# A change to a kernel

A Trainium2 kernel in raw Bass for eight cores. Each change is traced through the code before it is run; then its result is given, and at the end why.

## The inputs

From the reference program:

~~~python
kernel_name = 'mk_cond_resid_d2_seqx_r4_aa43ab'
_drawn_inputs = setup_inputs
def setup_inputs(seed: int=0):
    np.random.seed(seed)
    _w = jnp.asarray
    def _rec_inputs():
        import jax
        import jax.numpy as jnp
        _rk = jax.random.key(seed)
        x = -0.000125 + 0.9999 * jax.random.normal(jax.random.fold_in(_rk, 1), (4, 512, 256), jnp.float32)
        _lenS = 512 - jax.random.randint(jax.random.fold_in(_rk, 7), (4,), 0, max(1, 512 // 4) + 1, jnp.int32)
        _lenS2 = 512 - jax.random.randint(jax.random.fold_in(_rk, 8), (4,), 0, max(1, 512 // 4) + 1, jnp.int32)
        cond_1024 = -0.00493535 + 1.00056 * jax.random.normal(jax.random.fold_in(_rk, 11), (4, 256), jnp.float32)
        return (x, cond_1024)
    x, cond_1024 = _rec_inputs()
    def _L0_cond_setup():
        import jax, jax.numpy as jnp
        import numpy as np
        N, T, D, H = (64, 128, 256, 256)
        key = jax.random.key(seed)
        k1, k2, k3, k4 = jax.random.split(key, 4)
        x = jax.random.normal(k1, (N, T, D), dtype=jnp.float32)
        h0 = jax.random.normal(k2, (N, H), dtype=jnp.float32)
        Wx = jax.random.normal(k3, (D, H), dtype=jnp.float32) / jnp.sqrt(jnp.float32(D))
        Wh = jax.random.normal(k4, (H, H), dtype=jnp.float32) / jnp.sqrt(jnp.float32(H))
        b = jnp.zeros((H,), dtype=jnp.float32)
        return {'x': x, 'h0': h0, 'Wx': Wx, 'Wh': Wh, 'b': b}
    _L0_cond_all = _L0_cond_setup()
    _L0_cond_in = {k: v for k, v in _L0_cond_all.items() if k in ('Wx', 'Wh', 'b')}
    del _L0_cond_all
    def _L1_cond_setup():
        import jax, jax.numpy as jnp
        import numpy as np
        LATENT = 256
        key = jax.random.key(seed)
        k1, k2, k3, k4 = jax.random.split(key, 4)
        B, T, D = (64, 128, LATENT)
        h_t = jax.random.normal(k1, (B, D), dtype=jnp.float32)
        z = jax.random.normal(k2, (B, T, D), dtype=jnp.float32)
        bound = 1.0 / np.sqrt(2 * D)
        W = jax.random.uniform(k3, (D, 2 * D), minval=-bound, maxval=bound, dtype=jnp.float32)
        b = jax.random.uniform(k4, (D,), minval=-bound, maxval=bound, dtype=jnp.float32)
        alpha = jnp.full((D,), 0.1, dtype=jnp.float32)
        return {'h_t': h_t, 'z': z, 'W': W, 'b': b, 'alpha': alpha}
    _L1_cond_all = _L1_cond_setup()
    _L1_cond_in = {k: v for k, v in _L1_cond_all.items() if k in ('W', 'b', 'alpha')}
    del _L1_cond_all
    return {'x': x, 'cond_1024': cond_1024, 'L0_cond_Wx': _L0_cond_in['Wx'], 'L0_cond_Wh': _L0_cond_in['Wh'], 'L0_cond_b': _L0_cond_in['b'], 'L1_cond_W': _L1_cond_in['W'], 'L1_cond_b': _L1_cond_in['b'], 'L1_cond_alpha': _L1_cond_in['alpha']}
def setup_inputs(seed=0):
    import zlib
    import numpy as np
    out = dict(_drawn_inputs(seed))
    spreads = {'L0_cond_b': (0.0, 0.1), 'L1_cond_alpha': (0.10000000149011612, 0.6)}
    factors = {'L1_cond_b': 22.538}
    for name, (base, spread) in spreads.items():
        noise = np.random.default_rng([zlib.crc32(name.encode()), seed]).standard_normal(out[name].shape)
        drawn = base * np.exp(spread * noise) if base else spread * noise
        out[name] = jnp.asarray(drawn.astype(out[name].dtype))
    for name, factor in factors.items():
        out[name] = (out[name] * factor).astype(out[name].dtype)
    return out
~~~

## The kernel

This version passes the check below. Parts that the changes do not touch are left out, as marked.

~~~python
import numpy as np
import concourse.bass as bass
from concourse import mybir
from contextlib import ExitStack
BATCH, TIME, D = 4, 512, 256
CORES = 8
P = 128
TILE = 64
NC = D // P
CHUNKS = 64
STEPS = TIME // CHUNKS
AHEAD = 3
LAG = 2
FULL = 4
SWEEPS = 5
STEPS1 = STEPS * SWEEPS
LAST = STEPS1 - STEPS
BEGUN = FULL + LAG - 1
SLOPE_STEPS = 6
VECTORS = 4 * NC
AGREE = 2.0 ** -17
STORE_ENDS = 2, 4, 6, 7, 8
BANK = 512
FILL = 384
DMA_INC = 16
LOADS = (("vectors", "x5", "x6", "wx0"), ("x7", "wx1"), ("x0", "wh0", "wh1"), ("x1", "x2", "x3", "x4"), ("w1z0", "w1z1"), ("w1h0", "w1h1"))
def width(piece):
    return VECTORS if piece == "vectors" else NC * CHUNKS if piece[0] == "x" else NC * P
def two_recurrences(nc, loads, out):
    fp32 = mybir.dt.float32
    ALU = mybir.AluOpType
    ACT = mybir.ActivationFunctionType
    ctx = ExitStack()
    with ctx:
        def sb(name, shape, dtype=fp32):
            return ctx.enter_context(nc.sbuf_tensor(name, shape, dtype))
        def pb(name, banks=1):
            return ctx.enter_context(nc.psum_tensor(name, [P, BANK] if banks == 1 else [P, banks, BANK], fp32))
        def sem(name):
            return ctx.enter_context(nc.semaphore(name))
# ... lines 41 to 47 left out
        def halves_of(piece):
            return pieces[piece].rearrange("p (c r) -> p c r", c=NC)
        x_cols = [halves_of(f"x{k}") for k in range(STEPS)]
        wx_sb, wh_sb, w1z_sb, w1h_sb = ([halves_of(f"{name}{o}") for o in range(NC)] for name in ("wx", "wh", "w1z", "w1h"))
        bias0_cols, bias1_cols, alpha_cols, cond_cols = (pieces["vectors"][:, i * NC:(i + 1) * NC] for i in range(4))
# ... lines 53 to 55 left out
        leak = sb("leak", [P, NC])
        leak_steps = sb("leak_steps", [P, NC])
        xw = sb("xw", [P, STEPS, NC, CHUNKS])
        h0 = [sb(f"h0_{i}", [P, NC, CHUNKS + 1]) for i in range(2)]
        h1 = [sb(f"h1_{i}", [P, NC, CHUNKS]) for i in range(2)]
        early1 = [sb(f"early1_{i}", [P, NC, CHUNKS]) for i in range(FULL)]
# ... lines 62 to 67 left out
        gate = sb("gate", [P, 2, NC, CHUNKS])
        gated = sb("gated", [P, 2, NC, CHUNKS])
        squares = sb("squares", [P, 2, NC, CHUNKS])
        slopes = sb("slopes", [P, NC, CHUNKS])
        early_squares = [sb(f"early_squares_{u}", [P, NC, CHUNKS]) for u in range(FULL)]
        partly = sb("partly", [P, NC, CHUNKS])
        sloped = sb("sloped", [P, NC, CHUNKS])
        moves = sb("moves", [P, NC, CHUNKS])
# ... lines 76 to 80 left out
        acc0 = [pb(f"acc0_{i}") for i in range(2)]
        acc1 = [pb(f"acc1_{i}", NC) for i in range(2)]
        mixed = pb("mixed", NC)
        count = mixed[:, 1, :]
        def state0(t):
            return h0[t % 2][:, :, 1:CHUNKS + 1] if t % STEPS == STEPS - 1 else h0[t % 2][:, :, 0:CHUNKS]
        def state1(u):
            if u < FULL - 1:
                return early1[u + 1]
            return ends1 if u % STEPS == STEPS - 1 else h1[u % 2]
        def starts1(u):
            return early1[0] if u < STEPS else before1
        def square_place(u):
            return early_squares[u + 1][:, :, :] if u < FULL - 1 else squares[:, u % 2]
        def sum0(t):
            return acc0[t % 2][:, 0:NC * CHUNKS]
        x_banks = {6: acc0[0], 7: acc0[1], 0: acc1[1][:, 0, :], 1: acc1[1][:, 1, :], 2: acc1[0][:, 0, :], 3: acc1[1][:, 0, :], 4: acc1[0][:, 0, :]}
        def x_product(k):
            if k == 5:
                return mixed[:, :, 0:CHUNKS]
            return x_banks[k][:, 0:NC * CHUNKS].rearrange("p (o r) -> p o r", o=NC)
        loaded = [sem(f"part_{i}_loaded") for i in range(len(LOADS))]
        idle_ready = sem("idle_ready")
        cleared = sem("cleared")
        begun = sem("begun")
        leak_made = sem("leak_made")
        x_multiplied = sem("x_multiplied")
        xw_ready = sem("xw_ready")
        half0_ready = sem("half0_ready")
        fed0 = sem("fed0")
        h0_fed = sem("h0_fed")
        h0_known = sem("h0_known")
        summed0 = sem("summed0")
        z_ready = sem("z_ready")
        summed_z = sem("summed_z")
        summed1 = sem("summed1")
        gate_ready = sem("gate_ready")
        gated_ready = sem("gated_ready")
        mixed_ready = sem("mixed_ready")
        h1_ready = sem("h1_ready")
        h1_known = sem("h1_known")
        h1_last = sem("h1_last")
        squared = sem("squared")
        early_squared = sem("early_squared")
        bias1_spread = sem("bias1_spread")
        slope_steps = sem("slope_steps")
        early_slopes = sem("early_slopes")
        z_kept = sem("z_kept")
        z_copied = sem("z_copied")
        out_added = sem("out_added")
# ... lines 131 to 140 left out
        def if_again(engine):
            return engine.If(engine.value_load(again[0:1, 0:1]) != 0)
        def gates(u):
            return NC * (u + 2)
        def states1(u):
            return NC * (u - FULL + 2)
        def known0(t):
            return t - BEGUN + 1
        @block.sync
        def _(sp):
            for i in range(len(LOADS)):
                sp.dma_start(parts[i][:, :], loads[i]).then_inc(loaded[i], DMA_INC)
            for begin, end in zip((0,) + STORE_ENDS, STORE_ENDS):
                sp.wait_ge(out_added, end)
                sp.dma_start(out[:, begin:end], out_cols[:, begin:end]).then_inc(stored, DMA_INC)
            sp.wait_ge(told, 1)
            with if_again(sp):
                sp.sem_inc(sp_knows, 1)
                sp.wait_ge(finished, 1)
                sp.dma_start(out, out_cols[:, :, :, :]).then_inc(stored, DMA_INC)
                sp.wait_ge(stored, (len(STORE_ENDS) + 1) * DMA_INC)
            sp.wait_ge(stored, len(STORE_ENDS) * DMA_INC)
        @block.gpsimd
        def _(pool):
            pool.memset(ones[:, :], 1.0).then_inc(cleared, 1)
            def add_z(u):
                nc.gpsimd.tensor_tensor(z[u % 2][:, :, :], x_cols[u % STEPS], state0(u), ALU.add).then_inc(z_ready, 1)
            def next_starts():
                nc.gpsimd.tensor_copy(before1[:, :, 1:CHUNKS], ends1[:, :, 0:CHUNKS - 1])
                nc.gpsimd.tensor_copy(h1[1][:, :, 0], cond_cols)
                nc.gpsimd.tensor_copy(h1[1][:, :, 1:CHUNKS], ends1[:, :, 0:CHUNKS - 1]).then_inc(h1_ready, NC)
            def keep_starts0():
                return nc.gpsimd.tensor_copy(before0[:, :, :], h0[1][:, :, 0:CHUNKS])
            pool.wait_ge(told, 1)
            with if_again(pool):
                pool.wait_ge(sp_knows, 1)
                pool.wait_ge(h0_known, known0(STEPS1 - 2 + LAG))
                pool.sem_inc(h0_known, -known0(STEPS1 - 2 + LAG))
                pool.sem_inc(h1_last, -NC * SWEEPS)
                keep_starts0().then_inc(act_told, 1)
                pool.wait_ge(h0_known, 1)
                pool.sem_inc(h0_known, -1)
                pool.wait_ge(seeded1, 1)
                add_z(STEPS1 + 1)
                next_starts()
                pool.wait_ge(stored, len(STORE_ENDS) * DMA_INC)
                with pool.Fori(0, CHUNKS):
                    with if_again(pool):
                        for u in range(STEPS):
                            pool.wait_ge(h0_known, u + 1)
                            nc.gpsimd.tensor_tensor(out_cols[:, u, :, :], z[u % 2][:, :, :], (ends1 if u == STEPS - 1 else h1[u % 2])[:, :, :], ALU.add).then_inc(z_copied, 1)
                            if u == STEPS - 3:
                                nc.gpsimd.tensor_tensor(apart[:, 0], before0[:, :, 1:CHUNKS], h0[1][:, :, 1:CHUNKS], ALU.subtract).then_inc(checked, 1)
                                pool.wait_ge(checked, 1)
                                keep_starts0()
                            pool.wait_ge(z_copied, u + 1)
                            add_z(u + 2)
                        nc.gpsimd.tensor_tensor(apart[:, 1], before1[:, :, 1:CHUNKS], ends1[:, :, 0:CHUNKS - 1], ALU.subtract).then_inc(checked, 1)
                        pool.sem_inc(h0_known, -STEPS)
                        pool.sem_inc(z_copied, -STEPS)
                        pool.sem_inc(h1_last, -NC)
                        pool.wait_ge(pool_told, 1)
                        pool.sem_inc(pool_told, -1)
                        next_starts()
                pool.sem_inc(finished, 1)
        @block.tensor
        def _(pe):
            def product(out, rows, w, c, o, start=False):
                for j in range(P // TILE):
                    last = nc.tensor.matmul(out[TILE * j:TILE * (j + 1)], w[o][:, c, TILE * j:TILE * (j + 1)], rows,
                                            start=start, stop=False, skip_group_check=True)
                return last
            def whole_product(out, rows, w, c, o):
                return nc.tensor.matmul(out, w[o][:, c, :], rows, start=False, stop=False, skip_group_check=True)
            def multiply_x_half(k, o, start):
                for c in range(NC):
                    last = product(x_product(k)[:, o, :], x_cols[k][:, c, :], wx_sb, c, o, start=c == 0 and start)
                return last
            def multiply_x(k):
                multiply_x_half(k, 0, True)
                multiply_x_half(k, 1, False).then_inc(x_multiplied, 1)
            def recur0(t, halves=None, multiply=product):
                for c in range(NC):
                    if halves is not None:
                        pe.wait_ge(half0_ready, halves + c + 1)
                    for o in range(NC):
                        done = multiply(sum0(t)[:, o * CHUNKS:(o + 1) * CHUNKS], h0[(t - 1) % 2][:, c, 0:CHUNKS], wh_sb, c, o)
                    done.then_inc(summed0, 1)
            def multiply_z(u, alone=False, multiply=product):
                for o in range(NC):
                    for c in range(NC):
                        if alone:
                            done = multiply(acc1[u % 2][:, o, 0:CHUNKS], z[u % 2][:, c, :], w1z_sb, c, o, start=c == 0)
                        else:
                            done = multiply(acc1[u % 2][:, o, 0:CHUNKS], z[u % 2][:, c, :], w1z_sb, c, o)
                    if alone:
                        done.then_inc(summed_z, 1)
            def recur1(u, halves, multiply=product):
                for c in range(NC):
                    pe.wait_ge(h1_ready, halves + c + 1)
                    for o in range(NC):
                        done = multiply(acc1[u % 2][:, o, 0:CHUNKS], h1[(u - 1) % 2][:, c, :], w1h_sb, c, o)
                        if c == NC - 1:
                            done.then_inc(summed1, 1)
            def full_step(u, fed, multiplied, states, multiply=product):
                recur1(u, states, multiply)
                pe.wait_ge(h0_fed, fed)
                recur0(u + LAG, None, multiply)
                pe.wait_ge(z_ready, multiplied)
                multiply_z(u + 1, False, multiply)
            def full_steps(steps, multiply=product):
                for i in range(steps):
                    full_step(i, i + 1, i + 1, NC * i, multiply)
                pe.sem_inc(h0_fed, -steps)
                pe.sem_inc(z_ready, -steps)
                pe.sem_inc(h1_ready, -NC * steps)
            def count_agreed():
                pe.wait_ge(compared, 2)
                for layer in range(2):
                    done = nc.tensor.matmul(count[0:1, 0:1], agreed[:, layer:layer + 1], ones[:, :], start=layer == 0, stop=layer == 1)
                done.then_inc(counted, 1)
                pe.sem_inc(compared, -2)
            def fill(bank):
                nc.tensor.matmul(bank[:, 0:FILL], idle[:, 0:P], idle[:, :], start=True, stop=True, skip_group_check=True)
# ... lines 265 to 272 left out
                fill(acc1[1][:, o, :])
            fill(acc1[0][:, 0, :])
            pe.wait_ge(loaded[0], DMA_INC)
            multiply_x_half(6, 0, True)
            multiply_x_half(5, 0, True).then_inc(x_multiplied, 1)
            pe.wait_ge(loaded[1], DMA_INC)
            multiply_x_half(6, 1, False).then_inc(x_multiplied, 1)
            multiply_x_half(5, 1, True).then_inc(x_multiplied, 1)
            multiply_x(7)
            pe.wait_ge(loaded[2], DMA_INC)
            pe.wait_ge(fed0, 1)
            recur0(-2, 0)
            multiply_x(0)
            pe.wait_ge(fed0, 2)
            recur0(-1, NC)
            pe.wait_ge(loaded[3], DMA_INC)
            multiply_x(1)
            pe.wait_ge(h0_fed, 1)
            recur0(0)
            multiply_x(2)
            pe.wait_ge(loaded[4], DMA_INC)
            pe.wait_ge(loaded[5], DMA_INC)
            for t in range(1, BEGUN + 1):
                if t in (3, 4):
                    pe.wait_ge(xw_ready, t + 4)
                pe.wait_ge(z_ready, t)
                multiply_z(t - 2, alone=True)
                if t in (2, 3):
                    pe.wait_ge(gate_ready, gates(t - 3))
                    multiply_x(t + 1)
                pe.wait_ge(h0_fed, t + 1)
                recur0(t)
            pe.wait_ge(z_ready, FULL + 2)
            multiply_z(FULL)
            for u in range(FULL, STEPS1):
                full_step(u, u + LAG + 1, u + 3, NC * (u - FULL))
            count_agreed()
            pe.wait_ge(told, 1)
            with if_again(pe):
                pe.sem_inc(h0_fed, -(STEPS1 + LAG))
                pe.sem_inc(z_ready, -(STEPS1 + 2))
                pe.sem_inc(h1_ready, -NC * (STEPS1 - FULL))
                with pe.Fori(0, CHUNKS):
                    with if_again(pe):
# ... lines 317 to 322 left out
        def _(act):
            def seed0(t):
                return nc.scalar.activation(sum0(t), xw[:, t % STEPS, :, :].rearrange("p c r -> p (c r)"), ACT.Copy)
            def step0(t, n):
                if t % STEPS == STEPS - 1:
                    nc.scalar.activation(h0[t % 2][:, :, 0], cond_cols, ACT.Copy)
                act.wait_ge(summed0, n)
                return nc.scalar.activation(state0(t), sum0(t).rearrange("p (c r) -> p c r", c=NC), ACT.Tanh)
            def step0_halves(t, sums):
                for c in range(NC):
                    if t == -AHEAD:
                        act.wait_ge(x_multiplied, 1 + 2 * c)
                        tanh = nc.scalar.activation(state0(t)[:, c, :], sums[c], ACT.Tanh, bias=bias0_cols[:, c:c + 1])
                    else:
                        act.wait_ge(summed0, NC * (t + AHEAD))
                        tanh = nc.scalar.activation(state0(t)[:, c, :], sums[c], ACT.Tanh)
                    if t < -1:
                        tanh.then_inc(half0_ready, 1)
                    elif c == NC - 1:
                        tanh.then_inc(h0_fed, 1)
            def open_gate(u, c, biased=False):
                sums = acc1[u % 2][:, c, 0:CHUNKS]
                if biased:
                    opened = nc.scalar.activation(gate[:, u % 2, c, :], sums, ACT.Sigmoid, bias=bias1_cols[:, c:c + 1])
                else:
                    opened = nc.scalar.activation(gate[:, u % 2, c, :], sums, ACT.Sigmoid)
                opened.then_inc(gate_ready, 1)
            def square(u):
                if u == -1:
                    to, state = early_squares[0][:, :, 0:CHUNKS - 1], early1[0][:, :, 1:CHUNKS]
                else:
                    to, state = square_place(u), state1(u)[:, :, :]
                nc.scalar.activation(to, state, ACT.Square).then_inc(early_squared if u < FULL - 1 else squared, 1)
            def early_tanh1(u):
                for c in range(NC):
                    act.wait_ge(mixed_ready, gates(u - 1) + c + 1)
                    if u == -1:
                        tanh = nc.scalar.activation(early1[0][:, c, 1:CHUNKS], mixed[:, c, 0:CHUNKS - 1], ACT.Tanh)
                    else:
                        tanh = nc.scalar.activation(state1(u)[:, c, :], mixed[:, c, 0:CHUNKS], ACT.Tanh)
                    tanh.then_inc(h1_ready if u == FULL - 1 else h1_known, 1)
            def seed1(u):
                nc.scalar.activation(acc1[u % 2][:, :, 0:CHUNKS], bias1[:, :, :], ACT.Copy)
            act.wait_ge(cleared, 1)
            nc.scalar.activation(begun_signal[:, :], ones[:, :], ACT.Sigmoid)
            act.wait_ge(loaded[0], DMA_INC)
            step0_halves(-3, [mixed[:, c, 0:CHUNKS] for c in range(NC)])
            act.wait_ge(xw_ready, 1)
            seed0(-2).then_inc(fed0, 1)
            act.wait_ge(xw_ready, 3)
            seed0(-1).then_inc(fed0, 1)
            step0_halves(-2, [sum0(-2)[:, c * CHUNKS:(c + 1) * CHUNKS] for c in range(NC)])
            act.wait_ge(half0_ready, 2 * NC)
            nc.scalar.activation(h0[1][:, :, 0], cond_cols, ACT.Copy)
            act.wait_ge(xw_ready, 4)
            seed0(0)
            step0_halves(-1, [sum0(-1)[:, c * CHUNKS:(c + 1) * CHUNKS] for c in range(NC)])
            act.wait_ge(h0_fed, 1)
            act.wait_ge(xw_ready, 5)
            seed0(1)
            for t in range(BEGUN):
                step0(t, NC * (t + AHEAD)).then_inc(h0_fed, 1)
                for c in range(NC):
                    act.wait_ge(summed_z, NC * t + c + 1)
                    open_gate(t - 1, c, biased=True)
                if t >= 1:
                    early_tanh1(t - 2)
                if t < BEGUN - 1:
                    act.wait_ge(h0_fed, t + 2)
                    if t < 3:
                        act.wait_ge(xw_ready, 6 + t)
                    seed0(t + 2)
            act.wait_ge(bias1_spread, 1)
            act.wait_ge(gate_ready, gates(FULL - 1))
            seed1(FULL + 1)
            step0(BEGUN, NC * (BEGUN + AHEAD)).then_inc(h0_known, 1)
            early_tanh1(FULL - 1)
            seed0(BEGUN + 1).then_inc(h0_fed, 1)
            square(-1)
            square(0)
            act.wait_ge(h1_ready, states1(FULL - 1))
            square(FULL - 1)
            for u in range(FULL, STEPS1):
                j = u % STEPS
                for c in range(NC):
                    act.wait_ge(summed1, NC * (u - FULL) + c + 1)
                    open_gate(u, c)
                if u < FULL + 2:
                    square(u - FULL + 1)
                if u >= LAST:
                    nc.scalar.activation(out_cols[:, j, :, :], z[u % 2][:, :, :], ACT.Copy).then_inc(z_kept, 1)
                if u < STEPS1 - 1:
                    act.wait_ge(gate_ready, gates(u))
                    seed1(u + 2)
                for c in range(NC):
                    act.wait_ge(mixed_ready, gates(u - 1) + c + 1)
                    nc.scalar.activation(state1(u)[:, c, :], mixed[:, c, 0:CHUNKS], ACT.Tanh).then_inc(h1_last if j == STEPS - 1 else h1_ready, 1)
                if u < STEPS1 - 1:
                    step0(u + LAG, NC * (u + LAG + AHEAD)).then_inc(h0_known, 1)
                    seed0(u + LAG + 1).then_inc(h0_fed, 1)
                if u < LAST - 1:
                    if j == STEPS - 1:
# ... lines 425 to 429 left out
            with if_again(act):
# ... lines 431 to 433 left out
                act.sem_inc(act_told, -1)
                step0(STEPS1 - 1 + LAG, NC * (STEPS1 - 1 + LAG + AHEAD)).then_inc(h0_known, 1)
                seed0(STEPS1 + LAG).then_inc(h0_fed, 1)
                act.sem_inc(summed0, -NC * (STEPS1 + LAG - 1 + AHEAD))
                with act.Fori(0, CHUNKS):
                    with if_again(act):
                        for u in range(STEPS):
# ... lines 441 to 443 left out
                            for c in range(NC):
                                act.wait_ge(mixed_ready, NC * u + c + 1)
                                nc.scalar.activation(state1(STEPS + u)[:, c, :], mixed[:, c, 0:CHUNKS], ACT.Tanh).then_inc(h1_last if u == STEPS - 1 else h1_ready, 1)
                            step0(u + LAG, NC * (u + 1)).then_inc(h0_known, 1)
                            seed0(u + LAG + 1).then_inc(h0_fed, 1)
                        act.sem_inc(summed1, -NC * STEPS)
                        act.sem_inc(mixed_ready, -NC * STEPS)
# ... lines 451 to 454 left out
        def _(dve):
            def add_bias0(k, n):
                dve.wait_ge(x_multiplied, n)
                nc.vector.tensor_tensor(xw[:, k, :, :], x_product(k), bias0_cols.unsqueeze(2).broadcast_to([P, NC, CHUNKS]), ALU.add).then_inc(xw_ready, 1)
            def seed1(u):
                return nc.vector.tensor_copy(acc1[u % 2][:, :, 0:CHUNKS], bias1_cols.unsqueeze(2).broadcast_to([P, NC, CHUNKS]))
            def add_z(u):
                nc.vector.tensor_tensor(z[u % 2][:, :, :], x_cols[u % STEPS], state0(u), ALU.add).then_inc(z_ready, 1)
            def open_half(u, c, gates_done):
                dve.wait_ge(gate_ready, gates_done + c + 1)
                nc.vector.tensor_tensor(gated[:, u % 2, c, :], gate[:, u % 2, c, :], z[u % 2][:, c, :], ALU.mult).then_inc(gated_ready, 1)
            def mix_half(u, c, n, before=None):
                dve.wait_ge(gated_ready, NC * n + c + 1)
                if before is None:
                    step = nc.vector.tensor_tensor(mixed[:, c, 0:CHUNKS], leaked[:, c, :], gated[:, u % 2, c, :], ALU.add)
                else:
                    step = nc.vector.scalar_tensor_tensor(mixed[:, c, 0:CHUNKS], before[:, c, :], leak[:, c:c + 1], gated[:, u % 2, c, :], ALU.mult, ALU.add)
                step.then_inc(mixed_ready, 1)
            def mix(u):
                for c in range(NC):
                    open_half(u, c, gates(u - 1))
                for c in range(NC):
                    mix_half(u, c, u)
            def add_slope(factor):
                if factor < FULL:
                    dve.wait_ge(early_squared, factor + 1)
                elif factor % STEPS != STEPS - 1:
                    dve.wait_ge(squared, factor - FULL + 1)
                so_far = leak_steps[:, :].unsqueeze(2).broadcast_to([P, NC, CHUNKS - 1]) if factor % STEPS == 0 else slopes[:, :, 1:CHUNKS]
                return nc.vector.scalar_tensor_tensor(slopes[:, :, 1:CHUNKS], square_place(factor - 1)[:, :, 0:CHUNKS - 1], 1.0, so_far, ALU.subtract, ALU.mult)
            def multiply_leak(u):
                nc.vector.tensor_tensor(leaked[:, :, :], h1[(u - 1) % 2][:, :, :], leak[:, :].unsqueeze(2).broadcast_to([P, NC, CHUNKS]), ALU.mult)
            def keep_starts1():
                nc.vector.tensor_copy(before1[:, :, :], h1[1][:, :, :])
            def keep_starts0():
                nc.vector.tensor_copy(before0[:, :, :], h0[1][:, :, 0:CHUNKS])
            def slope_starts(u):
                done = (u // STEPS) * SLOPE_STEPS
                dve.wait_ge(slope_steps, done + 1)
                nc.vector.tensor_tensor(partly[:, :, 1:CHUNKS], slopes[:, :, 1:CHUNKS], starts1(u)[:, :, 0:CHUNKS - 1], ALU.mult).then_inc(slope_steps, 1)
            def finish_slope_starts(u):
                dve.wait_ge(squared, u - FULL + 1)
                dve.wait_ge(slope_steps, (u // STEPS) * SLOPE_STEPS + 2)
                nc.vector.scalar_tensor_tensor(sloped[:, :, 1:CHUNKS], square_place(u - 1)[:, :, 0:CHUNKS - 1], 1.0, partly[:, :, 1:CHUNKS], ALU.subtract, ALU.mult)\
                    .then_inc(slope_steps, 1)
            def next_starts1(u):
                done = (u // STEPS) * SLOPE_STEPS
                dve.wait_ge(slope_steps, done + 3)
                add_slope(u).then_inc(slope_steps, 1)
                for c in range(NC):
                    dve.wait_ge(h1_last, (u // STEPS) * NC + c + 1)
                    nc.vector.tensor_tensor(moves[:, c, 1:CHUNKS], ends1[:, c, 0:CHUNKS - 1], sloped[:, c, 1:CHUNKS], ALU.subtract).then_inc(slope_steps, 1)
                for c in range(NC):
                    dve.wait_ge(slope_steps, done + 5 + c)
                    nc.vector.tensor_tensor_scan(h1[1][:, c, :], slopes[:, c, :], moves[:, c, :], 0.0, ALU.mult, ALU.add).then_inc(h1_ready, 1)
            def difference(layer):
                started, ended = (before0[:, :, 1:CHUNKS], h0[1][:, :, 1:CHUNKS]) if layer == 0 else (before1[:, :, 1:CHUNKS], ends1[:, :, 0:CHUNKS - 1])
                nc.vector.tensor_tensor(apart[:, layer], started, ended, ALU.subtract).then_inc(checked, 1)
            def find_farthest(layer):
                dve.wait_ge(checked, 2 * layer + 1)
                nc.vector.tensor_reduce(farthest[:, layer:layer + 1], apart[:, layer], mybir.AxisListType.XY, ALU.max, apply_absolute_value=True).then_inc(checked, 1)
            def count_small(layer):
                dve.wait_ge(checked, 2 * layer + 2)
                nc.vector.tensor_scalar(agreed[:, layer:layer + 1], farthest[:, layer:layer + 1], AGREE, 1.0, ALU.is_le, ALU.mult).then_inc(compared, 1)
            def judge():
                dve.wait_ge(counted, 1)
                return nc.vector.tensor_scalar(again[:, :], count[0:1, 0:1], float(2 * P), 1.0, ALU.not_equal, ALU.mult)
            nc.vector.memset(idle[:, :], 0.0).then_inc(idle_ready, 1)
            nc.vector.memset(slopes[:, :, :], 0.0)
            dve.wait_ge(loaded[0], DMA_INC)
            nc.vector.tensor_copy(moves[:, :, 0], cond_cols)
            nc.vector.tensor_copy(early1[0][:, :, 0], cond_cols)
            nc.vector.tensor_scalar(leak[:, :], alpha_cols, -1.0, 1.0, ALU.mult, ALU.add).then_inc(leak_made, 1)
            nc.vector.tensor_copy(bias1[:, :, :], bias1_cols.unsqueeze(2).broadcast_to([P, NC, CHUNKS])).then_inc(bias1_spread, 1)
            add_bias0(6, 2)
            dve.wait_ge(half0_ready, NC)
            add_bias0(5, 3)
            add_bias0(7, 4)
            add_bias0(0, 5)
            add_bias0(1, 6)
            dve.wait_ge(h0_fed, 1)
            add_z(-1)
            add_bias0(2, 7)
            dve.wait_ge(h0_fed, 2)
            add_z(0)
            dve.wait_ge(leak_made, 1)
            nc.vector.tensor_scalar(leak_steps[:, :], leak[:, :], 0.0, 1.0, ALU.max, ALU.min).then_inc(leak_made, 1)
            for c in range(NC):
                dve.wait_ge(gate_ready, c + 1)
                nc.vector.tensor_tensor(mixed[:, c, 0:CHUNKS], gate[:, 1, c, :], z[1][:, c, :], ALU.mult).then_inc(mixed_ready, 1)
            for u in range(STEPS1):
                j = u % STEPS
                if u < FULL:
                    if u < STEPS.bit_length() - 1:
                        dve.wait_ge(leak_made, 2 + u)
                        nc.vector.tensor_tensor(leak_steps[:, :], leak_steps[:, :], leak_steps[:, :], ALU.mult).then_inc(leak_made, 1)
                    if u == 0:
                        dve.wait_ge(mixed_ready, NC)
                    dve.wait_ge(h0_fed, u + 3)
                    add_z(u + 1)
                    if u < 2:
                        add_bias0(u + 3, u + STEPS)
                    for c in range(NC):
                        open_half(u, c, gates(u - 1))
                    for c in range(NC):
                        dve.wait_ge(h1_known, NC * u + c + 1)
                        mix_half(u, c, u, early1[u])
                    if u == FULL - 2:
                        seed1(FULL)
                else:
# ... lines 565 to 569 left out
                if u == FULL - 1:
                    dve.wait_ge(h1_ready, states1(u))
                    multiply_leak(u + 1)
                    dve.wait_ge(h0_known, known0(u + 2))
                    add_z(u + 2)
                    add_slope(0).then_inc(early_slopes, 1)
                    dve.wait_ge(early_slopes, 1)
                    add_slope(1).then_inc(early_slopes, 1)
                elif u >= FULL and u < STEPS1 - 1:
                    if u < FULL + 2:
                        dve.wait_ge(early_slopes, u - FULL + 2)
                        add_slope(u - FULL + 2).then_inc(early_slopes, 1)
                        dve.wait_ge(early_slopes, u - FULL + 3)
                    if u < LAST and j == STEPS - 2:
                        add_slope(u).then_inc(slope_steps, 1)
                        slope_starts(u + 1)
                    elif u < LAST and j < STEPS - 1:
# ... lines 587 to 615 left out
            dve.wait_ge(told, 1)
            with if_again(dve):
                dve.sem_inc(gate_ready, -gates(STEPS1 - 1))
                dve.sem_inc(gated_ready, -NC * STEPS1)
                dve.sem_inc(checked, -4)
                dve.sem_inc(counted, -1)
                seed1(STEPS1 + 1).then_inc(seeded1, 1)
                with dve.Fori(0, CHUNKS):
                    with if_again(dve):
# ... lines 625 to 633 left out
                        dve.wait_ge(checked, 2)
                        nc.vector.tensor_reduce(farthest[:, :], apart[:, :], mybir.AxisListType.XY, ALU.max, apply_absolute_value=True).then_inc(checked, 1)
                        dve.wait_ge(checked, 3)
                        nc.vector.tensor_scalar(agreed[:, :], farthest[:, :], AGREE, 1.0, ALU.is_le, ALU.mult).then_inc(compared, 2)
                        judge().then_inc(checked, 1)
                        dve.wait_ge(checked, 4)
# ... lines 640 to 644 left out
def build_program(nc):
    loads = [nc.dram_tensor(f"part_{i}_dram", [P, sum(width(name) for name in names)], mybir.dt.float32, kind="ExternalInput").ap() for i, names in enumerate(LOADS)]
    out = nc.dram_tensor("out_dram", [P, STEPS, NC, CHUNKS], mybir.dt.float32, kind="ExternalOutput").ap()
    two_recurrences(nc, loads, out)
    return nc
# ... lines 650 to 652 left out
    def units(a):
        return np.ascontiguousarray(np.moveaxis(np.asarray(a).reshape(NC, P, -1), 0, 1))
    def cols(b):
        return units(b)[:, :, 0]
# ... lines 657 to 661 left out
    vectors = [cols(L0_cond_b), cols(L1_cond_b), cols(L1_cond_alpha)]
    xs, conds = np.asarray(x), np.asarray(cond_1024)
    maps = []
    for core in range(CORES):
# ... lines 666 to 674 left out
~~~

## The check

Each version is built for the chip and then run in the instruction-level simulator with its race detector on. The run must end, and the outputs must be finite and agree with the reference within bounds. A version can fail by a data race, a semaphore race, a deadlock, NaN or inf, wrong values, a read of memory that it has not written, or a refusal by the build. The simulator fills memory that was never written with NaN and refuses most reads of bytes that still belong to an earlier tile. The race detector takes semaphore waits and drains, with what follows from them, as order. Queue order serves between TensorE's matmuls and transposes, except in the row-tile case below; on another engine it does not order a compute instruction's write after an earlier compute instruction's read, whatever the distance. It also counts as data races, when nothing orders them, two engines on one PSUM bank and 32-partition quadrant, reads included; two matmuls from different row tiles of one tiling mode into one bank and quadrant; and two Pool instructions in which different Q7 cores both read or both write the same 16 partitions, the cores being counted from each operand's start partition. A wait on an engine's compute instruction covers its earlier compute instructions. Most reads of SBUF or PSUM bytes last written under another tensor's name are refused, padding included.

## Change 1, to the kernel above

~~~diff
--- before.py
+++ after.py
@@ -9,21 +9,23 @@
 NC = D // P
 CHUNKS = 64
 STEPS = TIME // CHUNKS
-AHEAD = 3
+AHEAD = 2
 LAG = 2
-FULL = 4
+EARLY = 1
+FULL = 6
 SWEEPS = 5
 STEPS1 = STEPS * SWEEPS
 LAST = STEPS1 - STEPS
 BEGUN = FULL + LAG - 1
 SLOPE_STEPS = 6
+POOL_SLOPES = FULL - 2
 VECTORS = 4 * NC
 AGREE = 2.0 ** -17
 STORE_ENDS = 2, 4, 6, 7, 8
 BANK = 512
 FILL = 384
 DMA_INC = 16
-LOADS = (("vectors", "x5", "x6", "wx0"), ("x7", "wx1"), ("x0", "wh0", "wh1"), ("x1", "x2", "x3", "x4"), ("w1z0", "w1z1"), ("w1h0", "w1h1"))
+LOADS = (("vectors", "x6", "wx0", "wx1"), ("x7", "x0", "x1", "wh0", "wh1"), ("x2", "w1z0", "w1z1"), ("x3", "x4", "x5"), ("w1h0", "w1h1"))
 def width(piece):
     return VECTORS if piece == "vectors" else NC * CHUNKS if piece[0] == "x" else NC * P
 def two_recurrences(nc, loads, out):
@@ -69,7 +71,9 @@
         gated = sb("gated", [P, 2, NC, CHUNKS])
         squares = sb("squares", [P, 2, NC, CHUNKS])
         slopes = sb("slopes", [P, NC, CHUNKS])
-        early_squares = [sb(f"early_squares_{u}", [P, NC, CHUNKS]) for u in range(FULL)]
+        early_squares = [sb(f"early_squares_{i}", [P, NC, CHUNKS]) for i in range(2)]
+        pool_squares = sb("pool_squares", [P, NC, CHUNKS - 1])
+        pool_slopes = sb("pool_slopes", [P, NC, CHUNKS - 1])
         partly = sb("partly", [P, NC, CHUNKS])
         sloped = sb("sloped", [P, NC, CHUNKS])
         moves = sb("moves", [P, NC, CHUNKS])
@@ -91,12 +95,12 @@
         def starts1(u):
             return early1[0] if u < STEPS else before1
         def square_place(u):
-            return early_squares[u + 1][:, :, :] if u < FULL - 1 else squares[:, u % 2]
+            return early_squares[u % 2][:, :, :] if u < FULL - 1 else squares[:, u % 2]
         def sum0(t):
             return acc0[t % 2][:, 0:NC * CHUNKS]
-        x_banks = {6: acc0[0], 7: acc0[1], 0: acc1[1][:, 0, :], 1: acc1[1][:, 1, :], 2: acc1[0][:, 0, :], 3: acc1[1][:, 0, :], 4: acc1[0][:, 0, :]}
+        x_banks = {7: acc0[1], 0: acc0[0], 1: acc1[1][:, 1, :], 2: acc1[1][:, 0, :], 3: acc1[0][:, 0, :], 4: acc1[1][:, 0, :], 5: acc1[0][:, 0, :]}
         def x_product(k):
-            if k == 5:
+            if k == 6:
                 return mixed[:, :, 0:CHUNKS]
             return x_banks[k][:, 0:NC * CHUNKS].rearrange("p (o r) -> p o r", o=NC)
         loaded = [sem(f"part_{i}_loaded") for i in range(len(LOADS))]
@@ -124,6 +128,7 @@
         early_squared = sem("early_squared")
         bias1_spread = sem("bias1_spread")
         slope_steps = sem("slope_steps")
+        pool_steps = sem("pool_steps")
         early_slopes = sem("early_slopes")
         z_kept = sem("z_kept")
         z_copied = sem("z_copied")
@@ -141,7 +146,9 @@
         def if_again(engine):
             return engine.If(engine.value_load(again[0:1, 0:1]) != 0)
         def gates(u):
-            return NC * (u + 2)
+            return NC * (u + EARLY + 1)
+        def summed(u):
+            return u + EARLY + 1
         def states1(u):
             return NC * (u - FULL + 2)
         def known0(t):
@@ -171,6 +178,23 @@
                 nc.gpsimd.tensor_copy(h1[1][:, :, 1:CHUNKS], ends1[:, :, 0:CHUNKS - 1]).then_inc(h1_ready, NC)
             def keep_starts0():
                 return nc.gpsimd.tensor_copy(before0[:, :, :], h0[1][:, :, 0:CHUNKS])
+            def multiply_slope(factor):
+                state = early1[0][:, :, 1:CHUNKS] if factor == 0 else early1[factor][:, :, 0:CHUNKS - 1]
+                so_far = leak_steps[:, :].unsqueeze(2).broadcast_to([P, NC, CHUNKS - 1]) if factor == 0 else slopes[:, :, 1:CHUNKS]
+                pool.wait_ge(h1_known, NC * (factor + EARLY))
+                nc.gpsimd.tensor_tensor(pool_squares[:, :, :], state, state, ALU.mult).then_inc(pool_steps, 1)
+                pool.wait_ge(pool_steps, 3 * factor + 1)
+                nc.gpsimd.tensor_tensor(pool_slopes[:, :, :], pool_squares[:, :, :], so_far, ALU.mult).then_inc(pool_steps, 1)
+                pool.wait_ge(pool_steps, 3 * factor + 2)
+                last = nc.gpsimd.tensor_tensor(slopes[:, :, 1:CHUNKS], pool_slopes[:, :, :], so_far, ALU.subtract)
+                if factor < POOL_SLOPES - 1:
+                    last.then_inc(pool_steps, 1)
+                    pool.wait_ge(pool_steps, 3 * factor + 3)
+                else:
+                    last.then_inc(early_slopes, 1)
+            pool.wait_ge(leak_made, STEPS.bit_length() + 1)
+            for factor in range(POOL_SLOPES):
+                multiply_slope(factor)
             pool.wait_ge(told, 1)
             with if_again(pool):
                 pool.wait_ge(sp_knows, 1)
@@ -273,44 +297,40 @@
                 fill(acc1[1][:, o, :])
             fill(acc1[0][:, 0, :])
             pe.wait_ge(loaded[0], DMA_INC)
-            multiply_x_half(6, 0, True)
-            multiply_x_half(5, 0, True).then_inc(x_multiplied, 1)
+            multiply_x_half(6, 0, True).then_inc(x_multiplied, 1)
+            multiply_x_half(6, 1, True).then_inc(x_multiplied, 1)
             pe.wait_ge(loaded[1], DMA_INC)
-            multiply_x_half(6, 1, False).then_inc(x_multiplied, 1)
-            multiply_x_half(5, 1, True).then_inc(x_multiplied, 1)
             multiply_x(7)
+            multiply_x(0)
+            pe.wait_ge(fed0, 1)
+            recur0(-1, 0)
+            multiply_x(1)
             pe.wait_ge(loaded[2], DMA_INC)
-            pe.wait_ge(fed0, 1)
-            recur0(-2, 0)
-            multiply_x(0)
-            pe.wait_ge(fed0, 2)
-            recur0(-1, NC)
-            pe.wait_ge(loaded[3], DMA_INC)
-            multiply_x(1)
+            multiply_x(2)
             pe.wait_ge(h0_fed, 1)
             recur0(0)
-            multiply_x(2)
-            pe.wait_ge(loaded[4], DMA_INC)
-            pe.wait_ge(loaded[5], DMA_INC)
+            pe.wait_ge(loaded[3], DMA_INC)
             for t in range(1, BEGUN + 1):
-                if t in (3, 4):
+                if t <= 4:
                     pe.wait_ge(xw_ready, t + 4)
-                pe.wait_ge(z_ready, t)
+                pe.wait_ge(z_ready, summed(t - 2))
                 multiply_z(t - 2, alone=True)
-                if t in (2, 3):
-                    pe.wait_ge(gate_ready, gates(t - 3))
-                    multiply_x(t + 1)
+                if t <= 3:
+                    if t > 1:
+                        pe.wait_ge(gate_ready, gates(t - 3))
+                    multiply_x(t + 2)
                 pe.wait_ge(h0_fed, t + 1)
                 recur0(t)
-            pe.wait_ge(z_ready, FULL + 2)
+            pe.wait_ge(loaded[4], DMA_INC)
+            pe.wait_ge(z_ready, summed(FULL))
             multiply_z(FULL)
             for u in range(FULL, STEPS1):
-                full_step(u, u + LAG + 1, u + 3, NC * (u - FULL))
+                full_step(u, u + LAG + 1, summed(u + 1), NC * (u - FULL))
             count_agreed()
             pe.wait_ge(told, 1)
             with if_again(pe):
                 pe.sem_inc(h0_fed, -(STEPS1 + LAG))
-                pe.sem_inc(z_ready, -(STEPS1 + 2))
+                pe.sem_inc(z_ready, -summed(STEPS1))
                 pe.sem_inc(h1_ready, -NC * (STEPS1 - FULL))
                 with pe.Fori(0, CHUNKS):
                     with if_again(pe):
@@ -328,18 +348,15 @@
                     nc.scalar.activation(h0[t % 2][:, :, 0], cond_cols, ACT.Copy)
                 act.wait_ge(summed0, n)
                 return nc.scalar.activation(state0(t), sum0(t).rearrange("p (c r) -> p c r", c=NC), ACT.Tanh)
-            def step0_halves(t, sums):
-                for c in range(NC):
-                    if t == -AHEAD:
-                        act.wait_ge(x_multiplied, 1 + 2 * c)
-                        tanh = nc.scalar.activation(state0(t)[:, c, :], sums[c], ACT.Tanh, bias=bias0_cols[:, c:c + 1])
-                    else:
-                        act.wait_ge(summed0, NC * (t + AHEAD))
-                        tanh = nc.scalar.activation(state0(t)[:, c, :], sums[c], ACT.Tanh)
-                    if t < -1:
-                        tanh.then_inc(half0_ready, 1)
-                    elif c == NC - 1:
-                        tanh.then_inc(h0_fed, 1)
+            def first_step0():
+                for c in range(NC):
+                    act.wait_ge(x_multiplied, 1 + c)
+                    nc.scalar.activation(state0(-2)[:, c, :], x_product(6)[:, c, :], ACT.Tanh, bias=bias0_cols[:, c:c + 1]).then_inc(half0_ready, 1)
+            def second_step0():
+                for c in range(NC):
+                    act.wait_ge(summed0, NC)
+                    tanh = nc.scalar.activation(state0(-1)[:, c, :], sum0(-1)[:, c * CHUNKS:(c + 1) * CHUNKS], ACT.Tanh)
+                tanh.then_inc(h0_fed, 1)
             def open_gate(u, c, biased=False):
                 sums = acc1[u % 2][:, c, 0:CHUNKS]
                 if biased:
@@ -348,10 +365,7 @@
                     opened = nc.scalar.activation(gate[:, u % 2, c, :], sums, ACT.Sigmoid)
                 opened.then_inc(gate_ready, 1)
             def square(u):
-                if u == -1:
-                    to, state = early_squares[0][:, :, 0:CHUNKS - 1], early1[0][:, :, 1:CHUNKS]
-                else:
-                    to, state = square_place(u), state1(u)[:, :, :]
+                to, state = square_place(u), state1(u)[:, :, :]
                 nc.scalar.activation(to, state, ACT.Square).then_inc(early_squared if u < FULL - 1 else squared, 1)
             def early_tanh1(u):
                 for c in range(NC):
@@ -366,31 +380,27 @@
             act.wait_ge(cleared, 1)
             nc.scalar.activation(begun_signal[:, :], ones[:, :], ACT.Sigmoid)
             act.wait_ge(loaded[0], DMA_INC)
-            step0_halves(-3, [mixed[:, c, 0:CHUNKS] for c in range(NC)])
+            first_step0()
+            nc.scalar.activation(h0[1][:, :, 0], cond_cols, ACT.Copy)
             act.wait_ge(xw_ready, 1)
-            seed0(-2).then_inc(fed0, 1)
+            seed0(-1).then_inc(fed0, 1)
             act.wait_ge(xw_ready, 3)
-            seed0(-1).then_inc(fed0, 1)
-            step0_halves(-2, [sum0(-2)[:, c * CHUNKS:(c + 1) * CHUNKS] for c in range(NC)])
-            act.wait_ge(half0_ready, 2 * NC)
-            nc.scalar.activation(h0[1][:, :, 0], cond_cols, ACT.Copy)
+            seed0(0)
+            second_step0()
+            act.wait_ge(h0_fed, 1)
             act.wait_ge(xw_ready, 4)
-            seed0(0)
-            step0_halves(-1, [sum0(-1)[:, c * CHUNKS:(c + 1) * CHUNKS] for c in range(NC)])
-            act.wait_ge(h0_fed, 1)
-            act.wait_ge(xw_ready, 5)
             seed0(1)
             for t in range(BEGUN):
                 step0(t, NC * (t + AHEAD)).then_inc(h0_fed, 1)
                 for c in range(NC):
-                    act.wait_ge(summed_z, NC * t + c + 1)
+                    act.wait_ge(summed_z, NC * (t + EARLY - 1) + c + 1)
                     open_gate(t - 1, c, biased=True)
-                if t >= 1:
+                if t >= 2 - EARLY:
                     early_tanh1(t - 2)
                 if t < BEGUN - 1:
                     act.wait_ge(h0_fed, t + 2)
-                    if t < 3:
-                        act.wait_ge(xw_ready, 6 + t)
+                    if t < 4:
+                        act.wait_ge(xw_ready, t + 5)
                     seed0(t + 2)
             act.wait_ge(bias1_spread, 1)
             act.wait_ge(gate_ready, gates(FULL - 1))
@@ -398,8 +408,8 @@
             step0(BEGUN, NC * (BEGUN + AHEAD)).then_inc(h0_known, 1)
             early_tanh1(FULL - 1)
             seed0(BEGUN + 1).then_inc(h0_fed, 1)
-            square(-1)
-            square(0)
+            square(FULL - 3)
+            square(FULL - 2)
             act.wait_ge(h1_ready, states1(FULL - 1))
             square(FULL - 1)
             for u in range(FULL, STEPS1):
@@ -407,8 +417,6 @@
                 for c in range(NC):
                     act.wait_ge(summed1, NC * (u - FULL) + c + 1)
                     open_gate(u, c)
-                if u < FULL + 2:
-                    square(u - FULL + 1)
                 if u >= LAST:
                     nc.scalar.activation(out_cols[:, j, :, :], z[u % 2][:, :, :], ACT.Copy).then_inc(z_kept, 1)
                 if u < STEPS1 - 1:
@@ -474,10 +482,14 @@
                 for c in range(NC):
                     open_half(u, c, gates(u - 1))
                 for c in range(NC):
-                    mix_half(u, c, u)
+                    mix_half(u, c, u + EARLY - 1)
+            def begin_mix(u):
+                for c in range(NC):
+                    dve.wait_ge(gate_ready, c + 1)
+                    nc.vector.tensor_tensor(mixed[:, c, 0:CHUNKS], gate[:, u % 2, c, :], z[u % 2][:, c, :], ALU.mult).then_inc(mixed_ready, 1)
             def add_slope(factor):
                 if factor < FULL:
-                    dve.wait_ge(early_squared, factor + 1)
+                    dve.wait_ge(early_squared, factor - POOL_SLOPES + 1)
                 elif factor % STEPS != STEPS - 1:
                     dve.wait_ge(squared, factor - FULL + 1)
                 so_far = leak_steps[:, :].unsqueeze(2).broadcast_to([P, NC, CHUNKS - 1]) if factor % STEPS == 0 else slopes[:, :, 1:CHUNKS]
@@ -526,39 +538,37 @@
             nc.vector.tensor_copy(early1[0][:, :, 0], cond_cols)
             nc.vector.tensor_scalar(leak[:, :], alpha_cols, -1.0, 1.0, ALU.mult, ALU.add).then_inc(leak_made, 1)
             nc.vector.tensor_copy(bias1[:, :, :], bias1_cols.unsqueeze(2).broadcast_to([P, NC, CHUNKS])).then_inc(bias1_spread, 1)
+            dve.wait_ge(leak_made, 1)
+            nc.vector.tensor_scalar(leak_steps[:, :], leak[:, :], 0.0, 1.0, ALU.max, ALU.min).then_inc(leak_made, 1)
+            for i in range(STEPS.bit_length() - 1):
+                dve.wait_ge(leak_made, 2 + i)
+                nc.vector.tensor_tensor(leak_steps[:, :], leak_steps[:, :], leak_steps[:, :], ALU.mult).then_inc(leak_made, 1)
+            add_bias0(7, 3)
+            dve.wait_ge(half0_ready, NC)
             add_bias0(6, 2)
-            dve.wait_ge(half0_ready, NC)
-            add_bias0(5, 3)
-            add_bias0(7, 4)
-            add_bias0(0, 5)
-            add_bias0(1, 6)
+            add_bias0(0, 4)
+            add_bias0(1, 5)
             dve.wait_ge(h0_fed, 1)
             add_z(-1)
-            add_bias0(2, 7)
+            add_bias0(2, 6)
             dve.wait_ge(h0_fed, 2)
             add_z(0)
-            dve.wait_ge(leak_made, 1)
-            nc.vector.tensor_scalar(leak_steps[:, :], leak[:, :], 0.0, 1.0, ALU.max, ALU.min).then_inc(leak_made, 1)
-            for c in range(NC):
-                dve.wait_ge(gate_ready, c + 1)
-                nc.vector.tensor_tensor(mixed[:, c, 0:CHUNKS], gate[:, 1, c, :], z[1][:, c, :], ALU.mult).then_inc(mixed_ready, 1)
+            add_bias0(3, 7)
+            begin_mix(-1)
             for u in range(STEPS1):
                 j = u % STEPS
                 if u < FULL:
-                    if u < STEPS.bit_length() - 1:
-                        dve.wait_ge(leak_made, 2 + u)
-                        nc.vector.tensor_tensor(leak_steps[:, :], leak_steps[:, :], leak_steps[:, :], ALU.mult).then_inc(leak_made, 1)
-                    if u == 0:
+                    if u == 1 - EARLY:
                         dve.wait_ge(mixed_ready, NC)
                     dve.wait_ge(h0_fed, u + 3)
                     add_z(u + 1)
-                    if u < 2:
-                        add_bias0(u + 3, u + STEPS)
                     for c in range(NC):
                         open_half(u, c, gates(u - 1))
+                    if u < 2:
+                        add_bias0(u + 4, u + 8)
                     for c in range(NC):
-                        dve.wait_ge(h1_known, NC * u + c + 1)
-                        mix_half(u, c, u, early1[u])
+                        dve.wait_ge(h1_known, NC * (u + EARLY - 1) + c + 1)
+                        mix_half(u, c, u + EARLY - 1, early1[u])
                     if u == FULL - 2:
                         seed1(FULL)
                 else:
@@ -572,14 +582,12 @@
                     multiply_leak(u + 1)
                     dve.wait_ge(h0_known, known0(u + 2))
                     add_z(u + 2)
-                    add_slope(0).then_inc(early_slopes, 1)
-                    dve.wait_ge(early_slopes, 1)
-                    add_slope(1).then_inc(early_slopes, 1)
+                    for i in range(2):
+                        dve.wait_ge(early_slopes, 1 + i)
+                        add_slope(POOL_SLOPES + i).then_inc(early_slopes, 1)
                 elif u >= FULL and u < STEPS1 - 1:
-                    if u < FULL + 2:
-                        dve.wait_ge(early_slopes, u - FULL + 2)
-                        add_slope(u - FULL + 2).then_inc(early_slopes, 1)
-                        dve.wait_ge(early_slopes, u - FULL + 3)
+                    if u == FULL:
+                        dve.wait_ge(early_slopes, 3)
                     if u < LAST and j == STEPS - 2:
                         add_slope(u).then_inc(slope_steps, 1)
                         slope_starts(u + 1)
@@ -616,7 +624,7 @@
             dve.wait_ge(told, 1)
             with if_again(dve):
                 dve.sem_inc(gate_ready, -gates(STEPS1 - 1))
-                dve.sem_inc(gated_ready, -NC * STEPS1)
+                dve.sem_inc(gated_ready, -NC * (STEPS1 + EARLY - 1))
                 dve.sem_inc(checked, -4)
                 dve.sem_inc(counted, -1)
                 seed1(STEPS1 + 1).then_inc(seeded1, 1)
~~~

### Trace

1. The diff, hunk by hunk.
 - Constants: AHEAD 3→2, FULL 4→6 (BEGUN 5→7), EARLY=1, POOL_SLOPES=4; LOADS regrouped from six parts into five.
 - Buffers: two `early_squares` indexed `u % 2`; new `pool_squares`, `pool_slopes`; `early1` grows to six tiles.
 - `x_banks`: x6 in `mixed`, 7 in acc0[1], 0 in acc0[0], 1/2/4 in acc1[1], 3/5 in acc1[0] bank 0. New semaphore `pool_steps`, helper `summed`.
 - Pool: `multiply_slope` for factors 0..3.
 - PE: prologue reordered, recur0(-2) gone, last load waited later.
 - ACT: `first_step0`, `second_step0`, new `xw_ready` numbers, early squares only for states 3 and 4.
 - DVE: leak powers moved up, add_bias0 order 7,6,0,1,2,3 then 4,5, `begin_mix`, early slopes 4 and 5.

2. Loads. PE part 0 holds x6, wx0, wx1; part 1 holds x7, x0, x1, wh; part 2 holds x2, w1z; part 3 holds x3..x5; part 4 holds w1h. Each first use follows its wait: `multiply_z(-1)` after loaded[2], `multiply_x(3)` after loaded[3], recur1 after loaded[4]. DVE's add_z reads x tiles only after an x_multiplied wait that PE raised behind the same load. The host packing lines are left out.

3. Product numbering. x_multiplied: x6 halves 1 and 2, x7=3, x0=4, x1=5, x2=6, x3=7, x4=8, x5=9. The add_bias0 waits are 3,2,4,5,6,7, then `u + 8` = 8,9 for k=4,5. xw_ready becomes 7:1, 6:2, 0:3, 1:4, 2:5, 3:6, 4:7, 5:8. ACT's seeds wait 1 (x7), 3 (x0), 4 (x1), then `t + 5` = 5..8 for x2..x5. Every number matches its producer; seed0(6) and seed0(7) use earlier entries.

4. PSUM reuse by the x products.
 - t=1: multiply_z(-1) overwrites acc1[1] after xw_ready 5, so x1 and x2 are read. x3 then goes into acc1[0].
 - t=2: xw_ready 6 frees acc1[0] for multiply_z(0); gate_ready 2 frees acc1[1] for x4.
 - t=3: xw_ready 7 frees acc1[1]; gate_ready 4 frees acc1[0] for x5.
 - t=4: xw_ready 8 frees acc1[0].
 - t=5..7 have no gate wait. Does multiply_z(3) race with gate 1? It needs z_ready 5, add_z(3) in DVE trip u=2, which follows trip 1's gate waits 5 and 6. The same chain gives gate 2 before multiply_z(4) and gate 3 before multiply_z(5).

5. Accumulation bits. multiply_x(7) and (0) start on half 0 and let half 1 overwrite under cleared bits, so columns 0..127 of both acc0 banks have set bits before the ACT seeds, and recur0 adds. The Trainium skill's PSUM page says ACT and DVE writes leave those bits alone. x6's two halves lie in separate `mixed` banks, each with its own start. ACT reads half 0 while PE may write half 1: different banks. DVE's read of `mixed` waits half0_ready 2, so it follows ACT's.

6. Layer 0 counts. summed0 is 2 after recur0(-1), 2(t+2) after recur0(t); step0 waits NC*(t+AHEAD), equal. h0_fed is 1 after second_step0, t+2 after step0(t): 8 at t=6; seed0(8) makes 9, and full_step(6) waits 9. The last is 42, the clear's STEPS1+LAG. known0(7)=1 matches the first h0_known, and the ACT clear is 2*43=86, recur0(41)'s count.

7. Buffer turnover near the new BEGUN. step0(7) now runs in the prologue, and its cond copy writes column 0 of h0[1] before its own wait. Could recur0(6) or add_z(5) still read state 5 there? step0(6) waited summed0 16, recur0(6)'s end; open_gate(5) waited summed_z 14, behind PE's z_ready 7, add_z(5). Ordered. seed0(8) overwrites the acc0[0] that step0(6) read on the same engine: step0(7)'s wait on recur0(7), which waited h0_fed 8, orders it. step0(1) over add_z(-1)'s input is ordered by summed_z at t=0.

8. DVE's old read of `mixed` and begin_mix's write. Queue order does not count. add_bias0(6) precedes xw_ready 3, ACT waits that before h0_fed 1, and DVE waits h0_fed 1 before begin_mix. Closed. In trip 0, mixed_ready 2 orders add_z(1) after begin_mix's read of z[1].

9. Layer 1 early trips. begin_mix gives mixed_ready 1,2; early_tanh1(-1) waits gates(-2)+c+1 = 1,2 and gives h1_known 2. Trip u waits 2u+c+1; trip 5 waits 12, from early_tanh1(4) writing early1[5], the last tile. early_tanh1(5) writes h1[1] and raises h1_ready to 2, which recur1(6) and multiply_leak(6) need. seed1(6) in trip 4 follows gate 4; seed1(7) follows gates(5)=14; multiply_z(6) needs z_ready 8, behind seed1(6).

10. Pool slopes. leak_made goes 1 (leak), 2 (clip), 3..5 (three squarings); Pool waits bit_length(8)+1 = 5, which also covers DVE's memset of `slopes`. Factor f waits h1_known 2(f+1), the end of early_tanh1(f-1), the writer of early1[f]; slices match the removed square(-1) and the old square reads. sq*s−s equals (sq−1)*s. Do the Q7 cores race? The Trainium skill's GPSIMD page says consecutive Pool instructions are no barrier between cores. Here every operand starts at partition 0, and each factor waits pool_steps 3f+1 and 3f+2, with 3f+3 between one factor and the next. All operands are SBUF, legal for Pool.

11. Slope handover. Pool's last subtract raises early_slopes to 1; DVE waits 1 and adds factor 4 (early_squared 1, square(3) in early_squares[1]), waits 2 and adds factor 5 (square(4), early_squares[0]). Trip 6 waits 3, and since 6 = STEPS-2 it runs add_slope(6) with squared 1 from square(5). Factors 0..7 are each applied once. square(4) reads early1[5] from its own engine; early_tanh1(5)'s mixed_ready wait follows DVE's h1_known wait, so it is covered. The ACT lines after `if j == STEPS - 1:` and DVE's later slope branch are left out.

12. Cycles. PE t=3 needs xw_ready 7 from DVE trip 0, which needs x_multiplied 8 from PE t=2, which needs only gate_ready 2 before it. PE t=4 needs add_bias0(5), which needs PE t=3 and gate 1, raised at ACT t=2. At the end, PE t=7 waits z_ready 7 from trip 4; trip 5 waits early_tanh1(4) at ACT t=6, after gate 5. add_slope(4) waits on square(3), which follows early_tanh1(5), fed by trip 5's already issued mixes. No cycle closes.

13. Weighing. No fault was found in the printed lines. The riskiest new access is Pool's in-place chain on `slopes`, then handed to DVE; `dve.wait_ge(early_slopes, 1 + i)` and the pool_steps waits close it. Some doubt stays with the omitted square and slope lines. The forecast is a pass.

Verdict before the run: it passes the check (chance of passing: 85 in 100).

### Result

The version passed the check. It also gave the right result on a Trainium2 chip.

## Why change 1 passed

A near version failed with a data race:

~~~text
PsumBankConflict: PSUM bank conflict (core 0): Activation READ(acc0_0) and the earlier PE WRITE(acc0_0) both use PSUM bank 0, partitions 0-31, and nothing orders them: the earlier instruction is PE instruction #18 and engine Activation is only synchronized with PE instructions through #15.
Prior Instruction I-208 :  PE Matmult out=[dt.float32@acc0_0_set+64:[[512, 64], [1, 64]]] in=[dt.float32@part_0_set+72:[[648, 128], [1, 64]], dt.float32@part_0_set+520:[[648, 128], [1, 64]]] start_tensor_calc=False stop_tensor_calc=False tile_size=(128, 64) tile_position=(0, 0) 
[cut]
~~~

From that version to this one (the hunks that bear on the fault; 3 others are left out):

~~~diff
--- before.py
+++ after.py
@@ -99,6 +99,8 @@
         def sum0(t):
             return acc0[t % 2][:, 0:NC * CHUNKS]
-        x_banks = {6: acc0[0], 7: acc0[1], 0: mixed[:, 0, :], 1: mixed[:, 1, :], 2: acc1[1][:, 0, :], 3: acc1[0][:, 0, :], 4: acc1[1][:, 0, :], 5: acc1[0][:, 0, :]}
+        x_banks = {7: acc0[1], 0: acc0[0], 1: acc1[1][:, 1, :], 2: acc1[1][:, 0, :], 3: acc1[0][:, 0, :], 4: acc1[1][:, 0, :], 5: acc1[0][:, 0, :]}
         def x_product(k):
+            if k == 6:
+                return mixed[:, :, 0:CHUNKS]
             return x_banks[k][:, 0:NC * CHUNKS].rearrange("p (o r) -> p o r", o=NC)
         loaded = [sem(f"part_{i}_loaded") for i in range(len(LOADS))]
@@ -297,5 +299,5 @@
             pe.wait_ge(loaded[0], DMA_INC)
             multiply_x_half(6, 0, True).then_inc(x_multiplied, 1)
-            multiply_x_half(6, 1, False).then_inc(x_multiplied, 1)
+            multiply_x_half(6, 1, True).then_inc(x_multiplied, 1)
             pe.wait_ge(loaded[1], DMA_INC)
             multiply_x(7)
@@ -350,5 +352,5 @@
                 for c in range(NC):
                     act.wait_ge(x_multiplied, 1 + c)
-                    nc.scalar.activation(state0(-2)[:, c, :], sum0(-2)[:, c * CHUNKS:(c + 1) * CHUNKS], ACT.Tanh, bias=bias0_cols[:, c:c + 1]).then_inc(half0_ready, 1)
+                    nc.scalar.activation(state0(-2)[:, c, :], x_product(6)[:, c, :], ACT.Tanh, bias=bias0_cols[:, c:c + 1]).then_inc(half0_ready, 1)
             def second_step0():
                 for c in range(NC):
~~~

`first_step0` lets ACT start on half 0 of the x6 product after `act.wait_ge(x_multiplied, 1 + c)`, while PE may still be writing half 1. `if k == 6: return mixed[:, :, 0:CHUNKS]` keeps this safe: `mixed` has one bank per half, so the two engines touch different banks. With each half in a bank of its own, `multiply_x_half(6, 1, True)` starts that bank without clearing the other half's bits.

The near version put x6 in `acc0[0]`, both halves in one bank, and ACT read `sum0(-2)` there. Its message names a PE write at `acc0_0_set+64`, which is half 1, with operands `part_0_set+72` (x6, c=1, after 8 vector columns and 64) and `part_0_set+520` (wx1, c=1). That is the third of the four matmuls of half 1, PE #18. ACT was synchronized only through #15, which by that count is the last matmul of half 0, the one that raised `x_multiplied` to 1.

Disjoint columns do not help. The deciding rule is in the message and in the Trainium skill's PSUM page: two engines on one bank and quadrant collide, reads included, whatever the columns. That page also records the error and wrong data on trn2. The near version was not run on a chip as far as the output shows.

The trace in hindsight. Step 5 decided it: "ACT reads half 0 while PE may write half 1: different banks" is the exact pair of the near version's message, here split over two banks.

One false claim, in step 12: PE t=2 "needs only gate_ready 2 before it". At t=2 PE also waits `xw_ready` 6, `z_ready` summed(0) = 2 and, earlier at t=1, `h0_fed` 2. The conclusion that no cycle closes still stands.

Step 13 ranked the Pool slope chain as the riskiest access and passed over the bank split.

Steps 2 and 11 rested partly on left-out lines, the host packing and the later square and slope branches; the pass settles that they fit.

To carry over. When a wait is split so that one engine reads half of a PSUM product while TensorE writes the other half, check that the halves lie in different banks or quadrants, and, where the product does not add onto a seed, that the first matmul in each bank and quadrant has its own start.
